# A change to a kernel

A Trainium2 kernel in raw Bass. Each change is traced through the code before it is run; then its result is given, and at the end why.

## The inputs

From the reference program:

~~~python
kernel_name = 'mk_flamingo_gated_d2_seqx_r4_f0cb65'
~~~

The reference program's inputs, by name, type and shape:

~~~text
x: float32 [16, 100, 256]
ctx_1024: float32 [16, 361, 256]
mask_Bx1xSxS2_bk1: bool [16, 1, 100, 361]
g_xattn: float32 [2]
g_ffn: float32 [2]
L0_xattn_Wq: float32 [256, 256]
L0_xattn_bq: float32 [256]
L0_xattn_Wk: float32 [256, 256]
L0_xattn_bk: float32 [256]
L0_xattn_Wv: float32 [256, 256]
L0_xattn_bv: float32 [256]
L0_xattn_Wo: float32 [256, 256]
L0_xattn_bo: float32 [256]
L0_ffn_W_gate_router: float32 [256, 8]
L0_ffn_expert_bias: float32 [8]
L0_ffn_Wg: float32 [8, 256, 192]
L0_ffn_Wu: float32 [8, 256, 192]
L0_ffn_Wd: float32 [8, 192, 256]
L0_ffn_Wg_s: float32 [256, 192]
L0_ffn_Wu_s: float32 [256, 192]
L0_ffn_Wd_s: float32 [192, 256]
L1_xattn_W_q: float32 [256, 256]
L1_xattn_W_k: float32 [256, 256]
L1_xattn_W_v: float32 [256, 256]
L1_xattn_W_o: float32 [256, 256]
L1_xattn_b_o: float32 [256]
L1_ffn_gate_W: float32 [8, 256]
L1_ffn_gate_b: float32 [8]
L1_ffn_wi_W: float32 [1024, 256]
L1_ffn_wi_b: float32 [1024]
L1_ffn_wo_W: float32 [256, 1024]
L1_ffn_wo_b: float32 [256]
L1_ffn_lora_A: float32 [8, 4, 256]
L1_ffn_lora_B: float32 [8, 1024, 4]
~~~

## The kernel

This version passes the check below. Parts that the changes do not touch are left out, as marked.

~~~python
import concourse.bass as bass
from concourse import mybir
from contextlib import ExitStack
F32 = mybir.dt.float32
BF16 = mybir.dt.bfloat16
U8 = mybir.dt.uint8
U32 = mybir.dt.uint32
ALU = mybir.AluOpType
ACT = mybir.ActivationFunctionType
AX = mybir.AxisListType
B, S, S2, D, H = 16, 100, 361, 256, 16
HD = D // H
P = 128
KT = D // P
HH = H // KT
GB = 4
NG = B // GB
GT = GB * S
# ... lines 19 to 22 left out
E, F = 8, 192
FTOT = F + E * F
NFT0 = -(-F // P) + E * F // P
E1, R1, F1 = 8, 4, 1024
NFT1 = F1 // P
EPS = 1e-5
ROUTE_EPS = 1e-20
MASKED = -1e15
SCALE = float(HD) ** -0.5
KPART = [0, 0, 0, 1, 1, 2]
QPART = [0, 1, 2, 0, 1, 0]
NST = len(KPART)
# ... lines 35 to 37 left out
def build(nc, io, out):
    ctx = ExitStack()
    with ctx:
        def sb(name, shape, dt=F32):
            return ctx.enter_context(nc.sbuf_tensor(name, shape, dt))
        def sem(name):
            return ctx.enter_context(nc.semaphore(name))
        def dram(name, shape, dt):
            return nc.dram_tensor(name, shape, dt, kind="Internal").ap()
        ps = ctx.enter_context(nc.psum_tensor("ps", [P, 8, 512], F32))
        x_sb = sb("x_sb", [S, B, D])
        ident = sb("ident", [P, P])
        iota8 = sb("iota8", [S, E])
        w_attn = [{n: sb(f"w{n}{l}", [P, KT, D]) for n in "qkvo"} for l in range(2)]
        bq4 = [sb(f"bq4_{l}", [P, KT]) for l in range(2)]
        bk = [sb(f"bk_{l}", [P, KT]) for l in range(2)]
        bv_b = sb("bv_b", [S, D])
        bo_b = [sb(f"bo_b{l}", [S, D]) for l in range(2)]
        gates = sb("gates", [P, 4])
        stat = sb("stat", [S, B, 6])
        mean_var = sb("mean_var", [S, B, 2])
        var_eps = sb("var_eps", [S, B])
        rstd = sb("rstd", [S, B])
        neg_half = sb("neg_half", [S, B])
        xn = sb("xn", [S, GB, D])
        xT = sb("xT", [P, KT, B * S])
# ... lines 64 to 78 stand in the diff
        sa = [{n: sem(f"a{l}_{n}") for n in AN} for l in range(2)]
        AD = ("ctx", "kst", "mload")
        sd = [{n: [sem(f"a{l}_{n}{p}") for p in range(2)] for n in AD} for l in range(2)]
        for l in range(2):
            sd[l]["kload"] = [[sem(f"a{l}_kload{half}{p}") for p in range(2)] for half in range(2)]
        s0 = {n: sem(f"f0_{n}") for n in ("lgT", "lg_copied", "lg", "sc", "rt", "wT", "wT_copied", "w_stored", "w_bc",
                                          "g", "u", "silu", "gu", "h", "y", "y_copied", "yT", "x")}
        s1 = {n: sem(f"f1_{n}") for n in ("lgT", "lg_copied", "lg", "rt", "rT", "rT_copied", "h_ready", "h", "y",
# ... lines 87 to 108 stand in the diff
        mp = asb("mp", [H, MROWS, S], BF16)
        masku = [asb(f"masku{p}", [S, S2], U8) for p in range(2)]
        maskTu = [asb(f"maskTu{p}", [P, NKT, S], U8) for p in range(2)]
        biasq = [asb(f"biasq{p}", [S, S2], BF16) for p in range(2)]
        biasT = [asb(f"biasT{p}", [P, NKT, S], BF16) for p in range(2)]
        ident_bf = asb("ident_bf", [P, P], BF16)
# ... lines 115 to 120 left out
        Wr = asb("Wr", [P, KT, E])
        ebias = asb("ebias", [S, E])
        Wg = asb("Wg", [P, KT, FTOT])
        Wu = asb("Wu", [P, KT, FTOT])
        Wd = asb("Wd", [P, NFT0, D])
# ... lines 126 to 131 left out
        oh = asb("oh", [S, 2, B, E])
        wsel = asb("wsel", [S, B, E])
        wsum = asb("wsum", [S, B])
# ... lines 135 to 143 stand in the diff
        wib = asb("wib", [P, NFT1])
        woT = Wu[:, :, :].rearrange("p k f -> p (k f)")[:, 0:NFT1 * D].rearrange("p (t n) -> p t n", t=NFT1)
        wob = asb("wob", [P, KT])
        BT = asb("BT", [E1 * R1, F1])
# ... lines 148 to 152 left out
        def tile_rows0(i):
            return F - P if i == 1 else P
        def scaled(i):
# ... lines 156 to 172 stand in the diff
                    sp.wait_ge(a["v_ready"], START + 2 * (n - 1))
                    sp.sem_inc(s_held, 1)
                    if l == 0:
                        sp.wait_ge(a["biasT"], START + n - 1)
# ... lines 177 to 190 left out
            def stack_load(l, n, p, idx, half, fresh):
# ... lines 192 to 195 left out
                if not fresh:
                    sp.wait_ge(a["sT"], START + NKT * NHG * (n - 2) + NKT * NHG // 2 * (half + 1))
                    sp.sem_inc(s_held, 1)
                c = slice(half * HH * S2, (half + 1) * HH * S2)
                sp.dma_start(KS[p][0:SROWS, c],
                             scr_k[p].rearrange("j k (d h) n -> (j k d) (h n)", h=H)[:, c]).then_inc(d["kload"][half][p], 16)
# ... lines 202 to 214 stand in the diff
                    stack_load(l, b + 2, u, i + 1, 0, False)
                if has_ctx:
                    ctx_load(l, b + 3, 1 - u, False)
                if has_k:
                    stack_load(l, b + 2, u, i + 1, 1, False)
            def attn(l):
# ... lines 221 to 240 stand in the diff
            sp.wait_ge(s0["w_stored"], START + 16)
            with sp.Fori(0, NG) as g:
                sp.wait_ge(s0["h"], START + scaled(NFT0 - 1) * g)
                sp.sem_inc(s_held, 1)
                sp.dma_start(wbc[:, :, :], scr_w[:, bass.ds(g * GT, GT)].partition_broadcast(P)).then_inc(s0["w_bc"], 16)
            attn(1)
            with sp.Fori(0, NG) as g:
                sp.wait_ge(s1["x"], START + GB * (g + 1))
                sp.sem_inc(s_held, 1)
                sp.dma_start(out[bass.ds(g * GB, GB)].rearrange("b s d -> s b d"),
                             x_sb[:, bass.ds(g * GB, GB), :]).then_inc(s_out, 16)
            sp.wait_ge(s_out, 16 * NG)
        @block.gpsimd
        def _(pool):
# ... lines 255 to 266 stand in the diff
                pool.sem_inc(s_held, 1)
                if not fresh:
                    pool.wait_ge(a["max"], START + H * (n - 1))
                    pool.sem_inc(s_held, 1)
                nc.gpsimd.tensor_scalar(biasq[p][:, :], masku[p][:, :], MASKED, None, ALU.mult).then_inc(a["bias"], 1)
            def biasT_(n, p, fresh):
                a, d = sa[0], sd[0]
                if not fresh:
                    pool.wait_ge(a["sT"], START + 3 * NHG * (n - 1))
                    pool.sem_inc(s_held, 1)
                nc.gpsimd.tensor_scalar(biasT[p][:, :, :], maskTu[p][:, :, :], MASKED, None, ALU.mult).then_inc(a["biasT"], 1)
            def k3(l, n):
                a = sa[l]
# ... lines 280 to 291 stand in the diff
                        k3(l, n)
                        if l == 0:
                            bias(n, u, i + 1, False)
# ... lines 295 to 301 stand in the diff
                    pool.wait_ge(s0["gu"], START + NFT0 * g + i + 1)
                    pool.wait_ge(s0["y"], START + NFT0 * g + i - 1)
                    e = (i - 2) * P // F
# ... lines 305 to 309 left out
                    else:
                        half = F * (e + 1) - (i - 2) * P
                        nc.gpsimd.tensor_tensor(hh[i % 2][0:half, :], gu[i % 2][0:half, :], wbc[0:half, e, :],
                                                ALU.mult).then_inc(s0["h"], 1)
# ... lines 314 to 332 stand in the diff
            act.dma_start(gates[:, 0:2], io["g_xattn"].partition_broadcast(P)).then_inc(s_const, 16)
            act.dma_start(gates[:, 2:4], io["g_ffn"].partition_broadcast(P)).then_inc(s_const, 16)
            act.dma_start(iota8[:, :], io["iota8"].partition_broadcast(S)).then_inc(s_const, 16)
# ... lines 336 to 383 stand in the diff
                    act.wait_ge(d["kst"][stored[0]], 16 * NST * stored[1])
                act.wait_ge(a["k_ready"], START + KT * n + m + 1)
                nc.scalar.activation(kp[:, 0, m, :], ps[:, 4 + m, 0:S2], ACT.Identity, bias=bk[l][:, m:m + 1]).then_inc(a["k1"], 1)
            def k_second(l, n):
                a = sa[l]
                act.wait_ge(a["k_rest1"], START + KT * (n + 1))
                nc.scalar.activation(kp[:, 1, :, :], kr[:, :, :], ACT.Copy).then_inc(a["k2"], 1)
            def v_copy(l, n, p, part):
                a = sa[l]
                act.wait_ge(a["v_ready"], START + 2 * n + part + 1)
                if part == 0:
                    nc.scalar.activation(V1[p][:, 0:2, :, 0:HD],
                                         ps[:, 4, :].rearrange("p (t h e) -> p t h e", t=2, h=H), ACT.Copy).then_inc(a["v_copied"], 1)
                else:
                    nc.scalar.activation(V1[p][0:KROWS[2], 2, :, 0:HD],
                                         ps[0:KROWS[2], 5, 0:D].rearrange("p (h e) -> p h e", h=H), ACT.Copy).then_inc(a["v_copied"], 1)
# ... lines 400 to 420 left out
            def step(l, b, u, i, has_o, has_k, has_b):
# ... lines 422 to 429 left out
                if has_k:
# ... lines 431 to 449 stand in the diff
                step(l, 0, 0, 0, False, True, True)
                step(l, 1, 1, 0, True, True, True)
                with act.Fori(1, B // 2 - 1) as i:
# ... lines 453 to 456 left out
                copy_o(l, B - 1)
# ... lines 458 to 464 stand in the diff
            nc.scalar.activation(wT[:, :].rearrange("e (g n) -> e g n", g=NG), ps[0:E, 0:NG, 0:GT], ACT.Copy).then_inc(s0["wT_copied"], 1)
            with act.Fori(0, NG) as g:
                for i in range(NFT0):
                    rows = tile_rows0(i)
                    act.wait_ge(s0["g"], START + NFT0 * g + i + 1)
                    act.wait_ge(s0["gu"], START + NFT0 * g + max(i - 1, 0))
# ... lines 471 to 482 stand in the diff
                for i in range(NFT1):
                    act.wait_ge(s1["h_ready"], START + NFT1 * g + i + 1)
                    act.wait_ge(s1["y"], START + NFT1 * g + i + 1)
                    nc.scalar.activation(hh[i % 2][:, :], ps[:, i % 2, 0:GT], ACT.Relu, bias=wib[:, i:i + 1]).then_inc(s1["h"], 1)
                act.wait_ge(s1["y"], START + NFT1 * (g + 1) + 2)
                for k in range(KT):
                    nc.scalar.activation(yT[:, k, :], ps[:, 4 + k, 0:GT], ACT.Identity,
# ... lines 490 to 536 stand in the diff
                for t in range(B):
# ... lines 538 to 549 left out
            def route():
                r = s0["rt"]
                sh = [S, B, E]
# ... lines 553 to 583 left out
            def k_rest(l, n, m):
                a = sa[l]
                if m == 0:
                    dve.wait_ge(a["k3"], START + n)
                dve.wait_ge(a["k1"], START + KT * n + m + 1)
                nc.vector.scalar_tensor_tensor(kr[:, m, :], ps[:, 4 + m, 0:S2], bk[l][:, m:m + 1], kp[:, 0, m, :],
                                               ALU.add, ALU.subtract).then_inc(a["k_rest1"], 1)
# ... lines 591 to 629 left out
            def add_attention(l, b):
                a = sa[l]
                dve.wait_ge(a["wo"], START + b + 1)
                nc.vector.tensor_tensor(xb[:, :], ps[0:S, 7, D:2 * D], bo_b[l][:, :], ALU.add).then_inc(a["addb"], 1)
                dve.wait_ge(a["addb"], START + b + 1)
# ... lines 635 to 641 stand in the diff
                    divide(l, b - 1)
                if has_k:
                    k_rest(l, b + 2, 1)
# ... lines 645 to 650 left out
                if has_o:
                    stats(p, b - 1, sa[l]["x"], b)
                if has_b:
                    maxima(l, b + 1, 1 - u, 12, H)
# ... lines 655 to 666 stand in the diff
                    for u in range(2):
                        step(l, 2 * i + u, u, i, True, True, True)
                for b in (B - 2, B - 1):
# ... lines 670 to 687 stand in the diff
                    b = g * GB + t
                    dve.wait_ge(s["yT"], START + KT * g + t // 2 + 1)
                    nc.vector.scalar_tensor_tensor(x_sb[:, b, :], ps[0:S, 6 + t // 2, (t % 2) * D:(t % 2 + 1) * D],
                                                   gates[0:S, 2 + l:3 + l], x_sb[:, b, :],
# ... lines 692 to 698 stand in the diff
                    dve.wait_ge(s0["silu"], START + NFT0 * g + i + 1)
# ... lines 700 to 703 left out
                    else:
                        dve.wait_ge(s0["h"], START + scaled(NFT0 - 1) * g + scaled(max(i - 2, 1)))
                        dst = gu[i % 2]
# ... lines 707 to 752 stand in the diff
                    pe.wait_ge(d["ctx"][p], (48 if l == 0 else 16) * (idx + 1))
                if not isinstance(n, int) or n >= 2:
                    pe.wait_ge(a["v_copied"], START + 2 * (n - 2) + m + 1)
                elif n == 1:
                    pe.wait_ge(a["k_rest1"], START + m + 1)
                for k in range(KT):
                    x = mm(ps[:, 4 + m, 0:S2], w_attn[l]["k"][:, k, m * P:(m + 1) * P], cT[p][:, k, :],
                           start=k == 0, stop=k == KT - 1)
                x.then_inc(a["k_ready"], 1)
            def project_v(l, n, p, part, last_k):
                a = sa[l]
                pe.wait_ge(a["k_rest1"], START + KT * last_k + part + 1)
                for t in ((0, 1), (2,))[part]:
                    dst = ps[0:KROWS[t], 4 + t // 2, (t % 2) * D:(t % 2 + 1) * D]
                    for k in range(KT):
                        x = mm(dst, cT[p][:, k, t * P:t * P + KROWS[t]], w_attn[l]["v"][:, k, :],
                               start=k == 0, stop=k == KT - 1)
                x.then_inc(a["v_ready"], 1)
# ... lines 771 to 827 left out
            def step(l, b, u, i, has_o, has_k, has_b):
# ... lines 829 to 837 left out
                for hg in range(NHG):
# ... lines 839 to 846 left out
                    if hg == 0 and has_o:
                        turn_on(l, b - 1)
                    if hg > 0:
# ... lines 850 to 876 stand in the diff
                    for u in range(2):
# ... lines 878 to 883 left out
            def turn_y(s, g, copies):
                pe.wait_ge(s["y_copied"], START + copies * (g + 1))
                pe.wait_ge(s["x"], START + GB * g)
                for t in range(GB):
                    for k in range(KT):
                        x = nc.tensor.transpose(ps[0:S, 6 + t // 2, (t % 2) * D + k * P:(t % 2) * D + (k + 1) * P],
# ... lines 890 to 902 stand in the diff
            x.then_inc(s0["lg"], 1)
# ... lines 904 to 933 left out
            with pe.Fori(0, NG) as g:
# ... lines 935 to 937 left out
                        down0(i - 2, g)
# ... lines 939 to 949 stand in the diff
                if b % HH == HH - 1:
                    x.then_inc(s1["lg"], 1)
            pe.wait_ge(s1["rt"], START + 6)
# ... lines 953 to 982 left out
def kernel(**inputs):
# ... lines 984 to 1009 left out
    arrays, io = {}, {}
    for n, v in lay.items():
        v = np.ascontiguousarray(v)
        arrays[f"in_{n}"] = v
        io[n] = nc.dram_tensor(f"in_{n}", v.shape, mybir.dt.from_np(v.dtype), kind="ExternalInput").ap()
# ... lines 1015 to 1018 left out
~~~

## The check

Each version is built for the chip and then run in the instruction-level simulator with its race detector on. The run must end, and the outputs must be finite and agree with the reference within bounds. A version can fail by a data race, a semaphore race, a deadlock, NaN or inf, wrong values, a read of memory that it has not written, or a refusal by the build. The simulator fills memory that was never written with NaN and refuses most reads of bytes that still belong to an earlier tile.

## Change 1, to the kernel above

~~~diff
--- before.py
+++ after.py
@@ -64,15 +64,20 @@
         scr_q = dram("scr_q", [B, NST, KT, P, S], BF16)
         scr_k = dram("scr_k", [2, NST, KT, P, S2], BF16)
         scr_w = dram("scr_w", [E, B * S], F32)
+        s_started = sem("counts_started")
+        s_ident = sem("ident_loaded")
+        s_bias = sem("key_query_bias_loaded")
         s_const = sem("const_loaded")
         s_x = [sem(f"x_loaded{g}") for g in range(NG)]
-        s_wa = [sem(f"attn_weights{l}") for l in range(2)]
+        s_wa = [{n: sem(f"attn{l}_w{n}") for n in "kqvo"} for l in range(2)]
+        s_wq = [sem(f"wq_scaled{l}") for l in range(2)]
         s_wf = [sem(f"ffn_weights{l}") for l in range(2)]
         s_setup = sem("setup_vec")
         s_gates = sem("gates_ready")
-        NORMS = ["q0", "f0", "q1", "f1"]
-        sn = {p: {n: sem(f"{p}_{n}") for n in ("stat", "mv", "veps", "rstd", "xn", "xnT", "xT")} for p in NORMS}
-        sq = [{n: sem(f"q{l}_{n}") for n in ("ready", "f32", "split", "stored")} for l in range(2)]
+        Q0, F0, Q1, F1N = range(4)
+        sn = {n: sem(f"norm_{n}") for n in ("stat", "mv", "veps", "rstd", "xn", "xnT", "xT0", "xT1")}
+        sq = [{n: sem(f"q_{n}{u}") for n in ("ready", "q1", "rest1", "q2", "q3", "stored")} for u in range(2)]
+        JQ = NG // 2
         AN = ("k_ready", "k1", "k_rest1", "k2", "k3", "v_ready", "v_copied", "bias", "biasT", "s_ready", "max",
               "mT", "msplit", "sT", "exp", "pv", "o_copied", "oT", "rec", "on", "onv", "onT", "onT_copied", "wo",
               "addb", "x")
@@ -87,22 +92,26 @@
                                           "y_copied", "yT", "x")}
         s_out = sem("out_stored")
         GA = E1 * R1 + E1
+        PARTS_REST = 5 * KT * S2 // 2 + 5 * KT * GT - KT * B * S - 3 * KT * GT
         with ExitStack() as parts:
             def psb(name, shape, dt=F32):
                 return parts.enter_context(nc.sbuf_tensor(name, shape, dt))
             kp = psb("kp", [P, 3, KT, S2], BF16)
             kr = psb("kr", [P, KT, S2])
-            qp = psb("qp", [P, 3, KT, GT], BF16)
+            qr = [psb(f"qr{u}", [P, KT, GT]) for u in range(2)]
+            qp = [psb(f"qp{u}", [P, 3, KT, GT], BF16) for u in range(2)]
         lgT = ctx.enter_context(nc.sbuf_tensor("lgT", [GA, B * S], F32))
         wrT = ctx.enter_context(nc.sbuf_tensor("wrT", [E1 * R1, B * S], F32))
+        gu = [ctx.enter_context(nc.sbuf_tensor(f"gu{p}", [P, GT], F32)) for p in range(2)]
+        hh = [ctx.enter_context(nc.sbuf_tensor(f"hh{p}", [P, GT], F32)) for p in range(2)]
+        yT = ctx.enter_context(nc.sbuf_tensor("yT", [P, KT, GT], F32))
+        parts_rest = ctx.enter_context(nc.sbuf_tensor("parts_rest", [P, PARTS_REST], F32))
         wT, rT = wrT[0:E, :], wrT[:, :]
         def asb(name, shape, dt=F32):
             return ctx.enter_context(nc.sbuf_tensor(name, shape, dt))
         cT = [asb(f"cT{p}", [P, KT, S2]) for p in range(2)]
         KS = [asb(f"KS{p}", [KSROWS, H * S2 + NKT * P - S2], BF16) for p in range(2)]
         QS = [asb(f"QS{p}", [KSROWS, H, S], BF16) for p in range(2)]
-        qf = asb("qf", [P, KT, GT])
-        qr = asb("qr", [P, KT, GT])
         V1 = [asb(f"V1_{p}", [P, NKT, H, HD + 1]) for p in range(2)]
         prob = asb("prob", [P, NKT, NHG, HQ * S])[:, :, :, :]
         mx = asb("mx", [S, H])
@@ -135,9 +144,6 @@
         wrec = asb("wrec", [S, B])
         wtok = asb("wtok", [S, B, E])
         sg = [asb(f"sg{p}", [P, GT]) for p in range(2)]
-        gu = [qr[:, p, :] for p in range(2)]
-        hh = [qf[:, p, :] for p in range(2)]
-        yT = asb("yT", [P, KT, GT])
         WgA = asb("WgA", [P, KT, GA])
         gb_b = asb("gb_b", [S, E1])
         wiT = Wg[:, :, 0:F1]
@@ -156,17 +162,14 @@
             return sum(1 + (t * P // F != (t * P + P - 1) // F) for t in range(i - 1))
         def tile_col0(i):
             return i * P if i < 2 else F + (i - 2) * P
-        NCONST = 16 * 12
+        NCONST = 16 * 9
         NSETUP = 8
         s_held = sem("held_waits")
         START = 1
-        COUNTED = [v for d in (*sn.values(), *sq, *sa, s0, s1) for v in d.values()]
+        COUNTED = [v for d in (sn, *sq, sa[0], s0, sa[1], s1) for v in d.values()]
         block = ctx.enter_context(nc.Block())
         @block.sync
         def _(sp):
-            for g in range(NG):
-                sp.dma_start(x_sb[:, g * GB:(g + 1) * GB, :],
-                             io["x"][g * GB:(g + 1) * GB].rearrange("b s d -> s b d")).then_inc(s_x[g], 16)
             def ctx_load(l, n, p, fresh):
                 a, d = sa[l], sd[l]
                 if not fresh:
@@ -202,13 +205,34 @@
                 c = slice(half * HH * S, (half + 1) * HH * S)
                 sp.dma_start(QS[p][0:SROWS].rearrange("r h n -> r (h n)")[:, c],
                              scr_q[n].rearrange("j k (d h) n -> (j k d) (h n)", h=H)[:, c]).then_inc(d["kload"][half][p], 16)
-            def q_store(l, g):
-                sp.wait_ge(sq[l]["split"], START + 4 * (g + 1))
+            def q_store(l, g, u, j):
+                q = sq[u]
+                sp.wait_ge(q["q3"], START + l * JQ + j + 1)
                 sp.sem_inc(s_held, 1)
-                for j in range(NST):
+                for r in range(NST):
                     for k in range(KT):
-                        sp.dma_start(scr_q[bass.ds(g * GB, GB), j, k].rearrange("b p n -> p b n"),
-                                     qp[:, QPART[j], k, :].rearrange("p (b n) -> p b n", b=GB)).then_inc(sq[l]["stored"], 16)
+                        sp.dma_start(scr_q[bass.ds(g * GB, GB), r, k].rearrange("b p n -> p b n"),
+                                     qp[u][:, QPART[r], k, :].rearrange("p (b n) -> p b n", b=GB)).then_inc(q["stored"], 16)
+            def x_load():
+                for g in range(NG):
+                    sp.dma_start(x_sb[:, g * GB:(g + 1) * GB, :],
+                                 io["x"][g * GB:(g + 1) * GB].rearrange("b s d -> s b d")).then_inc(s_x[g], 16)
+            def later_weights():
+                sp.dma_start(Wr[:, :, :], io["L0_ffn_W_gate_router"].rearrange("(k p) e -> p k e", p=P)).then_inc(s_wf[0], 16)
+                for w, sh, ro in ((Wg, "L0_ffn_Wg_s", "L0_ffn_Wg"), (Wu, "L0_ffn_Wu_s", "L0_ffn_Wu")):
+                    sp.dma_start(w[:, :, 0:F], io[sh].rearrange("(k p) f -> p k f", p=P)).then_inc(s_wf[0], 16)
+                    for k in range(KT):
+                        sp.dma_start(w[:, k, F:FTOT].rearrange("p (e f) -> p e f", e=E),
+                                     io[ro][:, k * P:(k + 1) * P].rearrange("e p f -> p e f")).then_inc(s_wf[0], 16)
+                sp.dma_start(Wd[:, 0, :], io["L0_ffn_Wd_s"][0:P]).then_inc(s_wf[0], 16)
+                sp.dma_start(Wd[0:F - P, 1, :], io["L0_ffn_Wd_s"][P:F]).then_inc(s_wf[0], 16)
+                sp.dma_start(Wd[:, 2:, :], io["L0_ffn_Wd"].rearrange("e f d -> (e f) d").rearrange("(t p) d -> p t d", p=P)).then_inc(s_wf[0], 16)
+                for n in "kqvo":
+                    sp.dma_start(w_attn[1][n][:, :, :], io[f"L1_xattn_W_{n}"].rearrange("(k p) n -> p k n", p=P)).then_inc(s_wa[1][n], 16)
+                sp.dma_start(WgA[:, :, 0:E1 * R1], io["loraAT"].rearrange("(k p) n -> p k n", p=P)).then_inc(s_wf[1], 16)
+                sp.dma_start(WgA[:, :, E1 * R1:GA], io["gateT"].rearrange("(k p) n -> p k n", p=P)).then_inc(s_wf[1], 16)
+                sp.dma_start(wib[:, :], io["L1_ffn_wi_b"]).then_inc(s_wf[1], 16)
+                sp.dma_start(BT[:, :], io["loraBT"]).then_inc(s_wf[1], 16)
             def step(l, b, u, i, has_ctx, has_k):
                 if has_k:
                     k_store(l, b + 2, u, i + 1)
@@ -221,20 +245,33 @@
                 if l == 1:
                     sp.wait_ge(sa[0]["x"], START + B)
                 ctx_load(l, 0, 0, True)
+                if l == 0:
+                    x_load()
                 ctx_load(l, 1, 1, True)
-                with sp.Fori(0, NG) as g:
-                    q_store(l, g)
-                sp.wait_ge(sq[l]["stored"], START + 16 * NST * KT * NG)
+                if l == 0:
+                    sp.wait_ge(s_started, 1)
+                    sp.wait_ge(s_setup, NSETUP)
                 for n in range(2):
                     k_store(l, n, n, 0)
+                q_store(l, 0, 0, 0)
+                sp.wait_ge(sq[0]["stored"], START + 16 * NST * KT * (l * JQ + 1))
+                for n in range(2):
                     for half in range(2):
                         stack_load(l, n, n, 0, half, True)
+                q_store(l, 1, 1, 0)
+                with sp.Fori(1, NG // 2) as j:
+                    for u in range(2):
+                        q_store(l, 2 * j + u, u, j)
+                for u in range(2):
+                    sp.wait_ge(sq[u]["stored"], START + 16 * NST * KT * JQ * (l + 1))
                 ctx_load(l, 2, 0, False)
                 with sp.Fori(0, B // 2 - 2) as i:
                     for u in range(2):
                         step(l, 2 * i + u, u, i, True, True)
                 for b in range(B - 4, B - 2):
                     step(l, b, b % 2, b // 2, b + 3 < B, True)
+                if l == 0:
+                    later_weights()
             attn(0)
             sp.wait_ge(s0["wT_copied"], START + 1)
             sp.dma_start(scr_w, wT[:, :]).then_inc(s0["w_stored"], 16)
@@ -255,12 +292,16 @@
             nc.gpsimd.memset(neg_half[:, :], -0.5).then_inc(s_setup, 1)
             for c in COUNTED:
                 pool.sem_inc(c, START)
+            pool.sem_inc(s_started, 1)
+            for p in range(2):
+                nc.gpsimd.memset(KS[p][:, :], 1.0).then_inc(s_setup, 1)
+                nc.gpsimd.memset(V1[p][:, :, :, :], 1.0).then_inc(s_setup, 1)
+            pool.wait_ge(s_setup, NSETUP)
             def norm(p):
-                pool.wait_ge(sn[p]["mv"], START + B)
-                nc.gpsimd.tensor_scalar(var_eps[:, :], mean_var[:, :, 1], EPS, None, ALU.add).then_inc(sn[p]["veps"], 1)
-                pool.wait_ge(sn[p]["veps"], START + 1)
-                pool.wait_ge(s_setup, NSETUP)
-                nc.gpsimd.tensor_tensor(rstd[:, :], var_eps[:, :], neg_half[:, :], ALU.pow).then_inc(sn[p]["rstd"], 1)
+                pool.wait_ge(sn["mv"], START + B * (p + 1))
+                nc.gpsimd.tensor_scalar(var_eps[:, :], mean_var[:, :, 1], EPS, None, ALU.add).then_inc(sn["veps"], 1)
+                pool.wait_ge(sn["veps"], START + p + 1)
+                nc.gpsimd.tensor_tensor(rstd[:, :], var_eps[:, :], neg_half[:, :], ALU.pow).then_inc(sn["rstd"], 1)
             def bias(n, p, idx, fresh):
                 a, d = sa[0], sd[0]
                 pool.wait_ge(d["ctx"][p], 48 * (idx + 1))
@@ -280,12 +321,20 @@
                 pool.wait_ge(a["k2"], START + n + 1)
                 nc.gpsimd.tensor_tensor(kp[:, 2, :, :], kr[:, :, :], kp[:, 1, :, :], ALU.subtract).then_inc(a["k3"], 1)
             def attn(l):
-                norm(NORMS[2 * l])
-                for n in range(2):
-                    if l == 0:
-                        bias(n, n, 0, True)
-                        biasT_(n, n, True)
-                    k3(l, n)
+                k3(l, 0)
+                norm(2 * l)
+                k3(l, 1)
+                if l == 0:
+                    bias(0, 0, 0, True)
+                with pool.Fori(0, NG // 2) as j:
+                    for u in range(2):
+                        q = sq[u]
+                        pool.wait_ge(q["q2"], START + l * JQ + j + 1)
+                        nc.gpsimd.tensor_tensor(qp[u][:, 2, :, :], qr[u][:, :, :], qp[u][:, 1, :, :], ALU.subtract).then_inc(q["q3"], 1)
+                if l == 0:
+                    biasT_(0, 0, True)
+                    bias(1, 1, 0, True)
+                    biasT_(1, 1, True)
                 with pool.Fori(0, B // 2 - 1) as i:
                     for u in range(2):
                         n = 2 * i + u + 2
@@ -295,7 +344,7 @@
                             biasT_(n, u, False)
             attn(0)
             pool.wait_ge(sa[0]["x"], START + B)
-            norm("f0")
+            norm(F0)
             with pool.Fori(0, NG) as g:
                 pool.wait_ge(s0["w_bc"], START + 16 * (g + 1))
                 for i in range(2, NFT0):
@@ -314,19 +363,19 @@
                         pool.wait_ge(s0["h"], START + own + 1)
                         nc.gpsimd.tensor_tensor(hh[i % 2][half:P, :], gu[i % 2][half:P, :], wbc[half:P, e + 1, :],
                                                 ALU.mult).then_inc(s0["h"], 1)
-            pool.wait_ge(s0["x"], START + B)
             attn(1)
             pool.wait_ge(sa[1]["x"], START + B)
-            norm("f1")
+            norm(F1N)
         @block.scalar
         def _(act):
-            act.dma_start(ident[:, :], io["ident"]).then_inc(s_const, 16)
-            act.dma_start(w_attn[0]["k"][:, :, :], io["L0_xattn_Wk"].rearrange("(k p) n -> p k n", p=P)).then_inc(s_wa[0], 16)
-            act.dma_start(w_attn[0]["q"][:, :, :], io["L0_xattn_Wq"].rearrange("(k p) n -> p k n", p=P)).then_inc(s_wa[0], 16)
-            act.dma_start(bq4[0][:, :], io["L0_xattn_bq"]).then_inc(s_const, 16)
-            act.dma_start(bk[0][:, :], io["L0_xattn_bk"]).then_inc(s_const, 16)
-            act.dma_start(w_attn[0]["v"][:, :, :], io["L0_xattn_Wv"].rearrange("(k p) n -> p k n", p=P)).then_inc(s_wa[0], 16)
-            act.dma_start(w_attn[0]["o"][:, :, :], io["L0_xattn_Wo"].rearrange("(k p) n -> p k n", p=P)).then_inc(s_wa[0], 16)
+            w0 = [w_attn[0][n] for n in "kqvo"]
+            act.dma_start(w0[0][:, :, :], io["L0_xattn_Wk"].rearrange("(k p) n -> p k n", p=P)).then_inc(s_wa[0]["k"], 16)
+            act.dma_start(bk[0][:, :], io["L0_xattn_bk"]).then_inc(s_bias, 16)
+            act.dma_start(bq4[0][:, :], io["L0_xattn_bq"]).then_inc(s_bias, 16)
+            act.dma_start(ident[:, :], io["ident"]).then_inc(s_ident, 16)
+            act.dma_start(w0[1][:, :, :], io["L0_xattn_Wq"].rearrange("(k p) n -> p k n", p=P)).then_inc(s_wa[0]["q"], 16)
+            act.dma_start(w0[2][:, :, :], io["L0_xattn_Wv"].rearrange("(k p) n -> p k n", p=P)).then_inc(s_wa[0]["v"], 16)
+            act.dma_start(w0[3][:, :, :], io["L0_xattn_Wo"].rearrange("(k p) n -> p k n", p=P)).then_inc(s_wa[0]["o"], 16)
             act.dma_start(bv_b[:, :], io["L0_xattn_bv"].partition_broadcast(S)).then_inc(s_const, 16)
             act.dma_start(bo_b[0][:, :], io["L0_xattn_bo"].partition_broadcast(S)).then_inc(s_const, 16)
             act.dma_start(bo_b[1][:, :], io["L1_xattn_b_o"].partition_broadcast(S)).then_inc(s_const, 16)
@@ -336,48 +385,36 @@
             act.dma_start(ebias[:, :], io["L0_ffn_expert_bias"].partition_broadcast(S)).then_inc(s_const, 16)
             act.dma_start(gb_b[:, :], io["L1_ffn_gate_b"].partition_broadcast(S)).then_inc(s_const, 16)
             act.dma_start(wob[:, :], io["L1_ffn_wo_b"]).then_inc(s_const, 16)
-            act.dma_start(Wr[:, :, :], io["L0_ffn_W_gate_router"].rearrange("(k p) e -> p k e", p=P)).then_inc(s_wf[0], 16)
-            for w, sh, ro in ((Wg, "L0_ffn_Wg_s", "L0_ffn_Wg"), (Wu, "L0_ffn_Wu_s", "L0_ffn_Wu")):
-                act.dma_start(w[:, :, 0:F], io[sh].rearrange("(k p) f -> p k f", p=P)).then_inc(s_wf[0], 16)
-                for k in range(KT):
-                    act.dma_start(w[:, k, F:FTOT].rearrange("p (e f) -> p e f", e=E),
-                                  io[ro][:, k * P:(k + 1) * P].rearrange("e p f -> p e f")).then_inc(s_wf[0], 16)
-            act.dma_start(Wd[:, 0, :], io["L0_ffn_Wd_s"][0:P]).then_inc(s_wf[0], 16)
-            act.dma_start(Wd[0:F - P, 1, :], io["L0_ffn_Wd_s"][P:F]).then_inc(s_wf[0], 16)
-            act.dma_start(Wd[:, 2:, :], io["L0_ffn_Wd"].rearrange("e f d -> (e f) d").rearrange("(t p) d -> p t d", p=P)).then_inc(s_wf[0], 16)
-            for n, key in (("k", "W_k"), ("q", "W_q"), ("v", "W_v"), ("o", "W_o")):
-                act.dma_start(w_attn[1][n][:, :, :], io[f"L1_xattn_{key}"].rearrange("(k p) n -> p k n", p=P)).then_inc(s_wa[1], 16)
-            act.dma_start(WgA[:, :, 0:E1 * R1], io["loraAT"].rearrange("(k p) n -> p k n", p=P)).then_inc(s_wf[1], 16)
-            act.dma_start(WgA[:, :, E1 * R1:GA], io["gateT"].rearrange("(k p) n -> p k n", p=P)).then_inc(s_wf[1], 16)
-            act.dma_start(wib[:, :], io["L1_ffn_wi_b"]).then_inc(s_wf[1], 16)
-            act.dma_start(BT[:, :], io["loraBT"]).then_inc(s_wf[1], 16)
-            act.wait_ge(s_const, NCONST)
-            nc.scalar.activation(gates[:, :], gates[:, :], ACT.Tanh).then_inc(s_gates, 1)
-            nc.scalar.activation(bq4[0][:, :], bq4[0][:, :], ACT.Copy, scale=SCALE).then_inc(s_gates, 1)
-            nc.scalar.activation(ident_bf[:, :], ident[:, :], ACT.Copy).then_inc(s_gates, 1)
-            act.wait_ge(s_setup, NSETUP)
-            act.wait_ge(s_gates, 3)
-            def norm(p, more):
+            act.wait_ge(s_started, 1)
+            act.wait_ge(s_bias, 32)
+            def norm(p):
                 with act.Fori(0, NG // 2) as j:
                     for u in range(2):
                         g = 2 * j + u
-                        act.wait_ge(sn[p]["xnT"], START + GB * (g + 1))
+                        act.wait_ge(sn["xnT"], START + GB + B * p + GB * (g + 1))
                         nc.scalar.activation(xT[:, :, bass.ds(g * GT, GT)], ps[:, 2 * u:2 * u + KT, 0:GT],
-                                             ACT.Copy).then_inc(sn[p]["xT"], 1)
-                        more(g, u)
-            def copy_q(l):
-                def run(g, u):
-                    act.wait_ge(sq[l]["split"], START + 4 * g)
-                    for k in range(KT):
-                        act.wait_ge(sq[l]["ready"], START + KT * g + k + 1)
-                        nc.scalar.activation(qf[:, k, :], ps[:, 4 + k, 0:GT], ACT.Identity, scale=SCALE,
-                                             bias=bq4[l][:, k:k + 1]).then_inc(sq[l]["f32"], 1)
-                return run
+                                             ACT.Copy).then_inc(sn[f"xT{u}"], 1)
+            def scale_q(l):
+                act.wait_ge(s_wa[l]["q"], 16)
+                nc.scalar.activation(w_attn[l]["q"][:, :, :], w_attn[l]["q"][:, :, :], ACT.Copy, scale=SCALE).then_inc(s_wq[l], 1)
+                if l == 0:
+                    nc.scalar.activation(bq4[0][:, :], bq4[0][:, :], ACT.Copy, scale=SCALE).then_inc(s_wq[l], 1)
+                    act.wait_ge(s_wq[l], 2)
+            def split_q(l):
+                with act.Fori(0, NG // 2) as j:
+                    for u in range(2):
+                        q = sq[u]
+                        act.wait_ge(q["stored"], START + 16 * NST * KT * (l * JQ + j))
+                        for m in range(KT):
+                            act.wait_ge(q["ready"], START + KT * (l * JQ + j) + m + 1)
+                            nc.scalar.activation(qp[u][:, 0, m, :], ps[:, 2 * u + m, 0:GT], ACT.Identity,
+                                                 bias=bq4[l][:, m:m + 1]).then_inc(q["q1"], 1)
+                        act.wait_ge(q["rest1"], START + KT * (l * JQ + j + 1))
+                        nc.scalar.activation(qp[u][:, 1, :, :], qr[u][:, :, :], ACT.Copy).then_inc(q["q2"], 1)
             def copy_logits(s, n):
-                def run(g, u):
+                for g in range(NG):
                     act.wait_ge(s["lgT"], START + g + 1)
-                    nc.scalar.activation(lgT[0:n, bass.ds(g * GT, GT)], ps[0:n, 4 + u, 0:GT], ACT.Copy).then_inc(s["lg_copied"], 1)
-                return run
+                    nc.scalar.activation(lgT[0:n, g * GT:(g + 1) * GT], ps[0:n, 4 + g, 0:GT], ACT.Copy).then_inc(s["lg_copied"], 1)
             def k_first(l, n, m, stored):
                 a, d = sa[l], sd[l]
                 if m == 0 and stored is not None:
@@ -431,19 +468,30 @@
                     k_second(l, b + 2)
                 exps(l, b, 1)
                 if has_b:
-                    v_copy(l, b + 1, 1 - u, 0)
+                    for part in range(2):
+                        v_copy(l, b + 1, 1 - u, part)
                 exps(l, b, 2)
-                if has_b:
-                    v_copy(l, b + 1, 1 - u, 1)
                 exps(l, b, 3)
                 if has_b:
                     max_load(l, b + 1, 1 - u)
             def attn(l):
-                norm(NORMS[2 * l], copy_q(l))
-                for n in range(2):
-                    for m in range(KT):
-                        k_first(l, n, m, (0, 1) if n else None)
-                    k_second(l, n)
+                if l == 1:
+                    act.wait_ge(s0["w_stored"], START + 16)
+                for m in range(KT):
+                    k_first(l, 0, m, None)
+                scale_q(l)
+                k_second(l, 0)
+                norm(2 * l)
+                for m in range(KT):
+                    k_first(l, 1, m, (0, 1))
+                k_second(l, 1)
+                split_q(l)
+                if l == 0:
+                    act.wait_ge(s_ident, 16)
+                    nc.scalar.activation(ident_bf[:, :], ident[:, :], ACT.Copy).then_inc(s_gates, 1)
+                    act.wait_ge(s_const, NCONST)
+                    nc.scalar.activation(gates[:, :], gates[:, :], ACT.Tanh).then_inc(s_gates, 1)
+                    act.wait_ge(s_setup, NSETUP)
                 for part in range(2):
                     v_copy(l, 0, 0, part)
                 max_load(l, 0, 0)
@@ -458,7 +506,8 @@
                 copy_on(l, B - 1)
             attn(0)
             act.wait_ge(sa[0]["x"], START + B)
-            norm("f0", copy_logits(s0, E))
+            norm(F0)
+            copy_logits(s0, E)
             act.wait_ge(s0["lg"], START + 1)
             nc.scalar.activation(sc[:, :, :], ps[0:S, 6, 0:B * E], ACT.Sigmoid).then_inc(s0["sc"], 1)
             act.wait_ge(s0["wT"], START + 1)
@@ -471,12 +520,12 @@
                     nc.scalar.activation(sg[i % 2][0:rows, :], ps[0:rows, i % 2, 0:GT], ACT.Silu).then_inc(s0["silu"], 1)
                 act.wait_ge(s0["y"], START + NFT0 * (g + 1))
                 nc.scalar.activation(yT[:, :, :], ps[:, 4:4 + KT, 0:GT], ACT.Copy).then_inc(s0["y_copied"], 1)
-            act.wait_ge(s0["x"], START + B)
             act.dma_start(wiT[:, :, :], io["wiT"].rearrange("(k p) n -> p k n", p=P)).then_inc(s_wf[1], 16)
             act.dma_start(woT[:, :, :], io["woT"].rearrange("(t p) n -> p t n", p=P)).then_inc(s_wf[1], 16)
             attn(1)
             act.wait_ge(sa[1]["x"], START + B)
-            norm("f1", copy_logits(s1, GA))
+            norm(F1N)
+            copy_logits(s1, GA)
             act.wait_ge(s1["rT"], START + 1)
             nc.scalar.activation(rT[:, :].rearrange("e (g n) -> e g n", g=NG), ps[0:E1 * R1, 0:NG, 0:GT], ACT.Copy).then_inc(s1["rT_copied"], 1)
             with act.Fori(0, NG) as g:
@@ -490,47 +539,34 @@
                                          bias=wob[:, k:k + 1]).then_inc(s1["y_copied"], 1)
         @block.vector
         def _(dve):
-            for p in range(2):
-                nc.vector.memset(KS[p][:, :], 1.0).then_inc(s_setup, 1)
-                nc.vector.memset(V1[p][:, :, :, :], 1.0).then_inc(s_setup, 1)
             nc.vector.memset(bq4[1][:, :], 0.0).then_inc(s_setup, 1)
             nc.vector.memset(bk[1][:, :], 0.0).then_inc(s_setup, 1)
             nc.vector.memset(ps[:, 6, :], 0.0).then_inc(s_setup, 1)
             def stats(p, b, done, count):
-                n = sn[p]
                 dve.wait_ge(done, START + count)
                 dve.sem_inc(s_held, 1)
-                nc.vector.bn_stats(stat[:, b, :], x_sb[:, b, :]).then_inc(n["stat"], 1)
+                nc.vector.bn_stats(stat[:, b, :], x_sb[:, b, :]).then_inc(sn["stat"], 1)
             def stats_end(p):
-                n = sn[p]
-                dve.wait_ge(n["stat"], START + B)
+                dve.wait_ge(sn["stat"], START + B * (p + 1))
                 for b in range(B):
-                    nc.vector.bn_aggr(mean_var[:, b, :], stat[:, b, :]).then_inc(n["mv"], 1)
-            def norm(p, more):
-                n = sn[p]
-                dve.wait_ge(n["rstd"], START + 1)
+                    nc.vector.bn_aggr(mean_var[:, b, :], stat[:, b, :]).then_inc(sn["mv"], 1)
+            def norm(p):
+                dve.wait_ge(sn["rstd"], START + p + 1)
+                with dve.Fori(0, NG) as g:
+                    for t in range(GB):
+                        b = g * GB + t
+                        dve.wait_ge(sn["xnT"], START + B * p + b + 1)
+                        nc.vector.tensor_scalar(xn[:, t, :], x_sb[:, b, :], mean_var[:, bass.ds(b, 1), 0], rstd[:, bass.ds(b, 1)],
+                                                ALU.subtract, ALU.mult).then_inc(sn["xn"], 1)
+            def split_q(l):
                 with dve.Fori(0, NG // 2) as j:
                     for u in range(2):
-                        g = 2 * j + u
-                        dve.wait_ge(n["xnT"], START + GB * g)
-                        for t in range(GB):
-                            b = g * GB + t
-                            nc.vector.tensor_scalar(xn[:, t, :], x_sb[:, b, :], mean_var[:, bass.ds(b, 1), 0], rstd[:, bass.ds(b, 1)],
-                                                    ALU.subtract, ALU.mult).then_inc(n["xn"], 1)
-                        more(g, u)
-            def split_q(l):
-                def run(g, u):
-                    q = sq[l]
-                    dve.wait_ge(q["f32"], START + KT * (g + 1))
-                    dve.wait_ge(q["stored"], START + 16 * NST * KT * g)
-                    nc.vector.tensor_copy(qp[:, 0, :, :], qf[:, :, :]).then_inc(q["split"], 1)
-                    dve.wait_ge(q["split"], START + 4 * g + 1)
-                    nc.vector.tensor_tensor(qr[:, :, :], qf[:, :, :], qp[:, 0, :, :], ALU.subtract).then_inc(q["split"], 1)
-                    dve.wait_ge(q["split"], START + 4 * g + 2)
-                    nc.vector.tensor_copy(qp[:, 1, :, :], qr[:, :, :]).then_inc(q["split"], 1)
-                    dve.wait_ge(q["split"], START + 4 * g + 3)
-                    nc.vector.tensor_tensor(qp[:, 2, :, :], qr[:, :, :], qp[:, 1, :, :], ALU.subtract).then_inc(q["split"], 1)
-                return run
+                        q = sq[u]
+                        dve.wait_ge(q["q3"], START + l * JQ + j)
+                        for m in range(KT):
+                            dve.wait_ge(q["q1"], START + KT * (l * JQ + j) + m + 1)
+                            nc.vector.scalar_tensor_tensor(qr[u][:, m, :], ps[:, 2 * u + m, 0:GT], bq4[l][:, m:m + 1], qp[u][:, 0, m, :],
+                                                           ALU.add, ALU.subtract).then_inc(q["rest1"], 1)
             def pick(r, n):
                 sh = [S, B, E]
                 dve.wait_ge(r, START + 1)
@@ -635,7 +671,7 @@
                 nc.vector.scalar_tensor_tensor(x_sb[:, b, :], xb[:, :], gates[0:S, l:l + 1], x_sb[:, b, :],
                                                ALU.mult, ALU.add).then_inc(a["x"], 1)
             def step(l, b, u, i, has_o, has_k, has_b):
-                p = NORMS[2 * l + 1]
+                p = 2 * l + 1
                 if has_k:
                     k_rest(l, b + 2, 0)
                 if has_o:
@@ -655,12 +691,17 @@
                 if has_b:
                     split_max(l, b + 1, (u, i + 1))
             def attn(l):
-                norm(NORMS[2 * l], split_q(l))
-                for n in range(2):
-                    for m in range(KT):
-                        k_rest(l, n, m)
+                for m in range(KT):
+                    k_rest(l, 0, m)
+                norm(2 * l)
+                for m in range(KT):
+                    k_rest(l, 1, m)
+                split_q(l)
                 maxima(l, 0, 0, 0, H)
                 split_max(l, 0, None)
+                if l == 0:
+                    dve.wait_ge(s_const, NCONST)
+                    dve.wait_ge(s_gates, 2)
                 step(l, 0, 0, 0, False, True, True)
                 step(l, 1, 1, 0, True, True, True)
                 with dve.Fori(1, B // 2 - 1) as i:
@@ -670,18 +711,17 @@
                     step(l, b, b % 2, b // 2, True, False, b + 1 < B)
                 divide(l, B - 1)
                 add_attention(l, B - 1)
-                stats(NORMS[2 * l + 1], B - 1, sa[l]["x"], B)
-                stats_end(NORMS[2 * l + 1])
-            dve.wait_ge(s_const, NCONST)
+                stats(2 * l + 1, B - 1, sa[l]["x"], B)
+                stats_end(2 * l + 1)
+            dve.wait_ge(s_started, 1)
             for g in range(NG):
                 dve.wait_ge(s_x[g], 16)
                 for t in range(GB):
-                    x = nc.vector.bn_stats(stat[:, g * GB + t, :], x_sb[:, g * GB + t, :]).then_inc(sn["q0"]["stat"], 1)
-            stats_end("q0")
-            dve.wait_ge(s_gates, 3)
+                    x = nc.vector.bn_stats(stat[:, g * GB + t, :], x_sb[:, g * GB + t, :]).then_inc(sn["stat"], 1)
+            stats_end(Q0)
             attn(0)
             dve.wait_ge(sa[0]["x"], START + B)
-            norm("f0", lambda g, u: None)
+            norm(F0)
             route()
             def residual(s, l, g):
                 for t in range(GB):
@@ -692,7 +732,7 @@
                                                    ALU.mult, ALU.add).then_inc(s["x"], 1)
                 if l == 0:
                     for t in range(GB):
-                        stats("q1", g * GB + t, s["x"], g * GB + t + 1)
+                        stats(Q1, g * GB + t, s["x"], g * GB + t + 1)
             with dve.Fori(0, NG) as g:
                 for i in range(NFT0):
                     rows = tile_rows0(i)
@@ -707,46 +747,47 @@
                     nc.vector.tensor_tensor(dst[0:rows, :], ps[0:rows, 2 + i % 2, 0:GT], sg[i % 2][0:rows, :],
                                             ALU.mult).then_inc(s0["gu"], 1)
                 residual(s0, 0, g)
-            stats_end("q1")
+            stats_end(Q1)
             dve.wait_ge(s0["x"], START + B)
             attn(1)
             dve.wait_ge(sa[1]["x"], START + B)
-            norm("f1", lambda g, u: None)
+            norm(F1N)
             choose()
             with dve.Fori(0, NG) as g:
                 residual(s1, 1, g)
         @block.tensor
         def _(pe):
             mm = nc.tensor.matmul
-            def norm(p, more):
-                n = sn[p]
+            def norm(p):
+                if p == Q0:
+                    pe.sem_inc(sn["xnT"], GB)
                 with pe.Fori(0, NG // 2) as j:
                     for u in range(2):
                         g = 2 * j + u
-                        pe.wait_ge(n["xT"], START + g)
+                        pe.wait_ge(sn[f"xT{u}"], START + JQ * p + j)
                         for t in range(GB):
-                            pe.wait_ge(n["xn"], START + GB * g + t + 1)
+                            pe.wait_ge(sn["xn"], START + B * p + GB * g + t + 1)
                             for k in range(KT):
                                 x = nc.tensor.transpose(ps[:, 2 * u + k, t * S:(t + 1) * S], xn[:, t, k * P:(k + 1) * P], ident[0:S, 0:S])
-                            x.then_inc(n["xnT"], 1)
-                        pe.wait_ge(n["xT"], START + g + 1)
-                        more(g, u)
+                            x.then_inc(sn["xnT"], 1)
+            def normed(p):
+                for u in range(2):
+                    pe.wait_ge(sn[f"xT{u}"], START + JQ * (p + 1))
             def project_q(l):
-                def run(g, u):
-                    pe.wait_ge(sq[l]["f32"], START + KT * g)
-                    for m in range(KT):
-                        for k in range(KT):
-                            x = mm(ps[:, 4 + m, 0:GT], w_attn[l]["q"][:, k, m * P:(m + 1) * P], xT[:, k, bass.ds(g * GT, GT)],
-                                   start=k == 0, stop=k == KT - 1)
-                        x.then_inc(sq[l]["ready"], 1)
-                return run
+                with pe.Fori(0, NG // 2) as j:
+                    for u in range(2):
+                        q = sq[u]
+                        pe.wait_ge(q["rest1"], START + KT * (l * JQ + j))
+                        for m in range(KT):
+                            for k in range(KT):
+                                x = mm(ps[:, 2 * u + m, 0:GT], w_attn[l]["q"][:, k, m * P:(m + 1) * P],
+                                       xT[:, k, bass.ds((2 * j + u) * GT, GT)], start=k == 0, stop=k == KT - 1)
+                            x.then_inc(q["ready"], 1)
             def logits(s, w, n):
-                def run(g, u):
-                    pe.wait_ge(s["lg_copied"], START + g)
+                for g in range(NG):
                     for k in range(KT):
-                        x = mm(ps[0:n, 4 + u, 0:GT], w[:, k, :], xT[:, k, bass.ds(g * GT, GT)], start=k == 0, stop=k == KT - 1)
+                        x = mm(ps[0:n, 4 + g, 0:GT], w[:, k, :], xT[:, k, g * GT:(g + 1) * GT], start=k == 0, stop=k == KT - 1)
                     x.then_inc(s["lgT"], 1)
-                return run
             def project_k(l, n, p, idx, m):
                 a, d = sa[l], sd[l]
                 if m == 0:
@@ -850,27 +891,38 @@
                         weigh(l, b, u, hg - 1)
                     if hg == 1 and has_o:
                         project_o(l, b - 1)
-                    if hg in (1, 2) and has_b:
-                        project_v(l, b + 1, 1 - u, hg - 1, b + 2 if has_k else B - 1)
+                    if hg == 1 and has_b:
+                        for part in range(2):
+                            project_v(l, b + 1, 1 - u, part, b + 2 if has_k else B - 1)
                 weigh(l, b, u, NHG - 1)
                 if has_b:
                     turn_max(l, b + 1, b)
             def attn(l):
-                pe.wait_ge(s_wa[l], 16 * 4)
-                norm(NORMS[2 * l], project_q(l))
-                pe.wait_ge(sq[l]["f32"], START + KT * NG)
+                pe.wait_ge(s_wa[l]["k"], 16)
+                for m in range(KT):
+                    project_k(l, 0, 0, 0, m)
+                norm(2 * l)
+                for m in range(KT):
+                    project_k(l, 1, 1, 0, m)
+                pe.wait_ge(s_wq[l], 1)
+                normed(2 * l)
+                project_q(l)
+                pe.wait_ge(s_wa[l]["v"], 16)
+                pe.wait_ge(s_wa[l]["o"], 16)
+                for part in range(2):
+                    project_v(l, 0, 0, part, 1)
+                for u in range(2):
+                    pe.wait_ge(sq[u]["rest1"], START + KT * JQ * (l + 1))
                 pe.sem_inc(sa[l]["exp"], 2)
                 pe.sem_inc(sa[l]["pv"], NHG)
-                for n in range(2):
-                    for m in range(KT):
-                        project_k(l, n, n, 0, m)
-                for part in range(2):
-                    project_v(l, 0, 0, part, 1)
                 for half in range(2):
                     pe.wait_ge(sd[l]["kload"][half][0], 32)
                 for h in range(H):
                     score(l, 0, 0, h)
                 turn_max(l, 0, None)
+                if l == 0:
+                    pe.wait_ge(s_setup, NSETUP)
+                    pe.wait_ge(s_gates, 1)
                 step(l, 0, 0, 0, False, True, True)
                 step(l, 1, 1, 0, True, True, True)
                 with pe.Fori(1, B // 2 - 1) as i:
@@ -890,13 +942,14 @@
                                                 yT[:, k, t * S:(t + 1) * S], ident[:, :])
                     if t % 2:
                         x.then_inc(s["yT"], 1)
-            pe.wait_ge(s_const, NCONST)
-            pe.wait_ge(s_setup, NSETUP)
-            pe.wait_ge(s_gates, 3)
+            pe.wait_ge(s_started, 1)
+            pe.wait_ge(s_ident, 16)
             attn(0)
             pe.wait_ge(sa[0]["x"], START + B)
             pe.wait_ge(s_wf[0], 16 * 10)
-            norm("f0", logits(s0, Wr, E))
+            norm(F0)
+            normed(F0)
+            logits(s0, Wr, E)
             pe.wait_ge(s0["lg_copied"], START + NG)
             for b in range(B):
                 x = nc.tensor.transpose(ps[0:S, 6, b * E:(b + 1) * E], lgT[0:E, b * S:(b + 1) * S], ident[0:E, 0:E])
@@ -939,11 +992,12 @@
                 down0(NFT0 - 2, g)
                 down0(NFT0 - 1, g)
                 turn_y(s0, g, 1)
-            pe.wait_ge(s0["x"], START + B)
             attn(1)
             pe.wait_ge(sa[1]["x"], START + B)
             pe.wait_ge(s_wf[1], 16 * 6)
-            norm("f1", logits(s1, WgA, GA))
+            norm(F1N)
+            normed(F1N)
+            logits(s1, WgA, GA)
             pe.wait_ge(s1["lg_copied"], START + NG)
             for b in range(B):
                 x = nc.tensor.transpose(ps[0:S, 6 + b // HH, (b % HH) * GA:(b % HH + 1) * GA], lgT[:, b * S:(b + 1) * S], ident[0:GA, 0:GA])
~~~

### Trace

1. Hunks in order.
   - Semaphores: `s_started`, `s_ident`, `s_bias`, `s_wq` are new; `s_wa` is split per weight; `sn` is shared by four norms; `sq` is per parity `u`.
   - SBUF: `qr`, `qp` are doubled inside `parts`; `gu`, `hh`, `yT`, `parts_rest` are overlaid on that region; `qf` goes.
   - `NCONST` becomes 144.
   - sync: `x_load`, `later_weights`, `q_store` by parity, new order in `attn`.
   - gpsimd: memsets of `KS` and `V1`, `norm(p)`, the `q3` loop.
   - scalar: weights scaled in place, `split_q`, unrolled `copy_logits`, both V copies after `exps(l, b, 1)`.
   - vector: per-token `norm`, `split_q` from PSUM.
   - tensor: K projection before the norm, Q in banks 0 to 3, logits in banks 4 to 7, both V parts at `hg == 1`.
   - Several waits on `s0["x"]` before `attn(1)` go.

2. Constants.
   - `s_const` gets `bv_b`, `bo_b` twice, `gates` twice, `iota8`, `ebias`, `gb_b`, `wob`: 9 DMAs, 144.
   - `s_setup`: `neg_half` 1, `KS` 2, `V1` 2, `bq4[1]`, `bk[1]`, bank 6: 8.
   - `s_wf[0]`: 1 + 6 + 3 = 10. `s_wf[1]`: 4 on sync plus `wiT` and `woT`, 6, waited as a total.
   - All match.

3. Overlay size in fp32 words: kp 1083 + kr 722 + qr 1600 + qp 2400 = 5805. After: lgT 1600 + wrT 1600 + gu 800 + hh 800 + yT 800 + `PARTS_REST` 205 = 5805. Both sides are 23220 bytes. Does `cT[0]` begin inside `qp1`? By element counts it begins exactly at its end. If the allocator rounded every tensor up to 32 bytes, the first side would end at 23264 and the second at 23232, putting 32 bytes of `cT[0]` under `qp1`. The printed lines do not state rounding, and the Trainium skill does not say. This stays a risk, not a finding. Total growth is about 820 bytes over the old 12800 + 9600.

4. Startup. Can a counted semaphore move before `START` is added? Tensor, scalar, vector and sync each have `wait_ge(s_started, 1)` before their first counted use, and gpsimd performs the increments itself. The early sync work touches only `sd` and `s_x`. Closed.

5. Norm slots. PE adds 4 to `xnT`. DVE waits `START + B * p + b + 1`. For p=0, b=0..3 need +1..+4, met by the 4. b=4 needs +5, the transpose of token 0, which frees slot 0. For p=1, b=0 needs +17; p=0 token 12, the last user of slot 0, brings 4+13=17. The last, p=3 b=15, needs +64, met by token 11 of that norm (4+48+12). Scalar waits +4+16p+4(g+1): all four transposes of the group. PE rewrites banks 2u at `START + JQ * p + j`, after the previous copy of that parity. Closed.

6. `stat`, `mv`, `rstd`: the order of users is Q0, F0, Q1, F1N, each adding 16, 16 and 1. `stats_end(p)` waits 16(p+1), gpsimd waits the same on `mv`, and DVE waits `rstd` at p+1. DVE reads the previous `rstd` before issuing later `bn_aggr`, so its overwrite follows.

7. Query split.
   - u=0, l=0, j=0: PE waits `rest1` START and writes banks 0 and 1; `normed` covers the earlier readers. Scalar writes `qp[0]` part 0; DVE waits `q1` and writes `qr[0]`; scalar waits `rest1` +2 and gives `q2`; gpsimd gives `q3`; sync stores 12 DMAs, 192.
   - j=1: scalar waits `stored` 192, DVE waits `q3` +1, PE waits `rest1` +2. These are the readers of `qp`, `qr` and the banks.
   - l=1, j=0: 384, +2, +4, the totals of layer 0.
   - Bank sharing: scalar reads bank 2u+m before `q1`, and DVE reads after it. The PSUM page of the Trainium skill counts even read against read as a collision; this order avoids it.

8. Does sync deadlock? `k_store(0)` needs k3(0), which is gpsimd's first attention operation. `k_store(1)` needs k3(1), after gpsimd's `norm`, which needs `mv`; DVE issues `stats_end(Q0)` before `attn`, and `x_load` came before the waits. Scalar's `k_first(l, 1, ...)` needs `kst[0]`, stored first by sync. `q_store(l, 0, 0, 0)` follows. Scalar's j=1 waits the j=0 store, whose data needs nothing later. Then `q_store(l,1,1,0)` and j=1. No cycle. `stack_load` of n=0 and 1 reads scr_q rows 0 and 1, both in group 0, after its full 192.

9. Scaling. PE waits `s_wq >= 1`; the weight activation is issued before the bias one on a FIFO engine. SCALE is 0.25, exact. `bq4[0]` is scaled after `s_bias` 32 and used after `s_wq` 2. `bk[0]` is covered by `s_bias`. `bq4[1]` and `bk[1]` are zeroed before the `s_setup` wait.

10. `ident_bf` is now written after `split_q`, while PE issues `score(l, 0, 0, h)` and `turn_max` before `wait_ge(s_gates, 1)`. Does `score` read it? Its lines are left out. `biasq` is released by `max` and `biasT` by `sT`, which suits a DVE use of the former and a PE use of the latter inside `step`, past the wait. No printed line shows an early read.

11. Both V parts at `hg == 1`. `project_v` part 1 waits `k_rest1` for b+2, m=1; DVE does it after `divide(l, b - 1)`, and scalar's `k_first` precedes `exps(l, b, 1)`. `project_o` is issued before V, so the output path does not wait on V. Scalar reads both parts before `exps` 2, and `project_k` waits `v_copied` per bank. Closed.

12. Entry into `attn(1)` without `s0["x"]`. DVE may still read banks 6 and 7; PE writes banks 4, 5 and 0 to 3 first. Banks 4 and 5 are free because `turn_y` waited `y_copied`. Scores follow `rest1`, which DVE gives after its residuals. `kp` reaches 4332 bytes over lgT; `kr` and `qr0` reach wrT at 6400, whose store is waited by `act.wait_ge(s0["w_stored"], START + 16)`. `qp` over `hh` and `yT` is written after PE's `ready`, behind its own reads. `wiT` and `woT` load after the last `s0["y"]`, hence after the gate and up matmuls.

13. Logits use banks 4 to 7 once each, after `sa[l]["x"]` reached B; the transposes into bank 6 wait `lg_copied` NG. `later_weights` finishes under the waits on `s_wf` and `s_wa[1]`.

14. Forecast: the riskiest printed access is `kr` and `qr0` over `wrT`, closed by the `w_stored` wait. What remains is allocator rounding at the end of `qp1`, which would appear as a race with `cT[0]`, and the unseen `score`. The printed lines favour a pass.

Verdict before the run: it passes the check (chance of passing: 68 in 100).

### Result

The version failed with a data race.

~~~text
RaceCondition: Single-core race (core 0)
WRITE(qp1) without proper synchronization with prior op READ(cT0) which is PE instruction #57, but this WRITE is only synchronized with PE instructions through #48.
Prior Instruction I-4366 :  PE Matmult wait:S[a0_k_rest1]>=4 out=[dt.float32@ps_set+2048:[[4096, 128], [1, 256]]] in=[dt.float32@wv0_set:[[512, 128], [1, 256]], dt.float32@cT0_set:[[722, 128], [1, 128]]] start_tensor_calc=True stop_tensor_calc=False tile_size=(128, 128) tile_position=(0, 0) 
Current Instruction I-805 :  PL TensorTensor wait:S[q_q21]>=R[Pool_tmp_800] out=[dt.bfloat16@qp1_set+1600:[[2400, 128], [1, 800]]] in=[dt.float32@qr1_set:[[800, 128], [1, 800]], dt.bfloat16@qp1_set+800:[[2400, 128], [1, 800]]] op=AluOpType.subtract  update:S[q_q31]++1
~~~

## Trying a fix

Step 3 found this: by its rounded ends, 23264 against 23232 bytes, `cT0` starts 32 bytes inside `qp1`. The Pool write reaches element 1600 + 800 = 2400, the end of `qp1`, while PE reads `cT0` from its start. `PARTS_REST` needs 864 bytes, 216 words, not 205.

~~~diff
--- before.py
+++ after.py
@@ -93,5 +93,5 @@
         s_out = sem("out_stored")
         GA = E1 * R1 + E1
-        PARTS_REST = 5 * KT * S2 // 2 + 5 * KT * GT - KT * B * S - 3 * KT * GT
+        PARTS_REST = 5 * KT * S2 // 2 + 5 * KT * GT - KT * B * S - 3 * KT * GT + 11
         with ExitStack() as parts:
             def psb(name, shape, dt=F32):
~~~

With 11 more words the second side is 22400 + 864 = 23264 bytes, the rounded end of `qp1`, so `cT0` no longer shares bytes with it. If rounding is to 64 bytes, 32 bytes would still be missing. The patch costs 32 bytes per partition, and left-out tensors hide the space total. Reuse of the region in layer 1 and the unseen body of `score` may still hide a second fault; a pass is likelier. Chance of passing: 77 in 100.

The patched version passed the check.

The run confirms that longer filler removes the overlap; it was not run on a chip, and it does not test the rounding unit alone. The patch cures the fault for 32 bytes per partition. "216 words" is not the least: 209 words, 836 bytes, already round to 864. Nor would "32 bytes would still be missing" hold: with 64-byte rounding both sides end at 23296.

## Why change 1 failed

A tensor occupies its rounded size, so equal element totals do not make two overlaid groups equally long; where two tensors share bytes by accident, no wait was placed to order their uses. Before the change `kp`, `kr` and one `qp` ended at 12064 rounded, below the 12800 of `lgT` and `wrT`.

The built addresses overlap, so a chip can be harmed: query bits replace the first eight context columns of `cT0` in its `k` = 0 half, and V uses them if the write lands first (not run). The 32-byte unit is inferred.

The trace in hindsight. Step 3 reached the fault and step 14 set it aside. Step 3 had the rounded ends, then called them "a risk, not a finding". Step 14 even named the race with `cT[0]`, yet forecast a pass.

The formula leaves zero slack, while 4332 and 2888 are not multiples of 32. Rounding to 32 bytes adds 44 bytes to the first side and only 12 to the other.

Step 3 also did not ask what would order the `q3` write against `project_v`; nothing printed does.

Step 12 left out part of the overlay. By the rounded layout `qr1` spans 10464 to 13664, over `wrT` and `gu0`, and `qp0` covers the rest of `gu0`, `gu1` and part of `hh`. The patched version passed with these overlaps in place.

To carry over. When a change overlays two groups of buffers and sizes the filler from element counts, add up each tensor at its rounded size and compare the end of the longer side with the start of the next live buffer.
